# A change to a kernel

A Trainium2 kernel in raw Bass. Each change is traced through the code before it is run; then its result is given, and at the end why.

## The inputs

From the reference program:

~~~python
kernel_name = 'mk_prb_d2_jaxref_r8_a70e6d'
~~~

The reference program's inputs, by name, type and shape:

~~~text
L0_attn_x: float32 [16, 512, 128]
L0_attn_norm_w: float32 [128]
L0_attn_Wq: float32 [128, 128]
L0_attn_Wk: float32 [128, 64]
L0_attn_Wv: float32 [128, 64]
L0_attn_Wo: float32 [128, 128]
L0_attn_gate: float32 []
L0_attn_log_temperature: float32 []
L0_ffn_Wr: float32 [128, 16]
L0_ffn_br: float32 [16]
L0_ffn_W1: float32 [16, 128, 256]
L0_ffn_b1: float32 [16, 256]
L0_ffn_W2: float32 [16, 256, 128]
L0_ffn_b2: float32 [16, 128]
L1_attn_w_q: float32 [128, 128]
L1_attn_w_k: float32 [128, 32]
L1_attn_w_v: float32 [128, 32]
L1_attn_w_o: float32 [128, 128]
L1_attn_g: float32 [128]
L1_ffn_router_w: float32 [8, 128]
L1_ffn_gate_w: float32 [8, 352, 128]
L1_ffn_up_w: float32 [8, 352, 128]
L1_ffn_down_w: float32 [8, 128, 352]
~~~

## The kernel

This version passes the check below. Parts that the changes do not touch are left out, as marked.

~~~python
from contextlib import ExitStack
import numpy as np
import concourse.bass as bass
from concourse import mybir
F32 = mybir.dt.float32
BF16 = mybir.dt.bfloat16
U32 = mybir.dt.uint32
ALU = mybir.AluOpType
ACT = mybir.ActivationFunctionType
AX = mybir.AxisListType.X
P = 128
D = 128
NB, L = 16, 512
T = NB * L
NT = L // P
# ... lines 16 to 30 left out
class Chain:
    def __init__(self, eng, sem, per, passed_count=None):
        self.eng, self.sem, self.per, self.passed = eng, sem, per, passed_count
    def at(self, b):
        self.base, self.n = b * self.per, 0
    def link(self, ins):
        self.n += 1
        ins.then_inc(self.sem, 1)
        self.eng.wait_ge(self.sem, self.base + self.n)
    def link_apart(self, ins):
        self.n += 1
        ins.then_inc(self.sem, 1)
        self.eng.wait_ge(self.sem, self.base + self.n)
# ... lines 44 to 46 left out
def passed(eng, count):
    eng.sem_inc(count, 1)
# ... lines 49 to 59 left out
    def sb(name, shape, dt=F32):
        return ctx.enter_context(nc.sbuf_tensor(name, shape, dt))
# ... lines 62 to 68 left out
def setup(nc, k, i):
    with ExitStack() as ctx:
        sb, ps, sem = allocators(nc, ctx)
# ... lines 72 to 78 left out
        with nc.Block() as block:
# ... lines 80 to 109 left out
            def _(dve):
# ... lines 111 to 121 left out
                nc.vector.tensor_scalar(k.temp[:, 2:3], k.temp[:, 1:2], -1.0, 80.0, ALU.mult, ALU.add).then_inc(dve_made, 1)
                dve.wait_ge(dve_made, 2)
                nc.vector.tensor_scalar(k.temp[:, 3:4], k.temp[:, 2:3], 0.0, None, ALU.min)
def layer0_attention(nc, k, x_d, base_d, meta_d, xs_d):
    with ExitStack() as ctx:
        sb, ps, sem = allocators(nc, ctx)
# ... lines 128 to 171 left out
        x_used, stats_ready, rstd_ready, xn_ready = sem("a_x_used"), sem("a_stats"), sem("a_rstd_r"), sem("a_xn_r")
        xT_ps, xT_sb, proj_ps, prj_sb, sq_ready = sem("a_xT_ps"), sem("a_xT_sb"), sem("a_proj"), sem("a_prj_sb"), sem("a_sq_r")
        ss_ready, fac_ready, qkv_ready = sem("a_ss_r"), sem("a_fac_r"), sem("a_qkv_r")
        qT_ps, qT_sb, kT_ps, kT_sb = sem("a_qT_ps"), sem("a_qT_sb"), sem("a_kT_ps"), sem("a_kT_sb")
        oh_ready, rank_ps, rank_used, dl_ready, el_ready, meta_ready = (
# ... lines 177 to 191 left out
        with nc.Block() as block:
            @block.sync
            def _(sp):
                def load(b, i, p):
                    sp.wait_ge(x_used, b + 1)
                    passed(sp, k.passed_sp)
                    sp.dma_start(x[:, p], x_d[bass.ds(b * L, L), :].rearrange("(t p) d -> p t d", p=P)).then_inc(x_in[p], 16)
# ... lines 199 to 217 left out
            def _(dve):
                pro = Chain(dve, dve_pro, PRO_DVE_A, k.passed_dve)
                main = Chain(dve, dve_main, 1, k.passed_dve)
                def prologue(b, i, p):
# ... lines 222 to 235 left out
                    last.then_inc(xn_ready, 1)
                    dve.wait_ge(xn_ready, b + 1)
                    dve.wait_ge(wo_used, b + 1)
                    nc.vector.scalar_tensor_tensor(xs[:, p], xn[:, p], 2.0, x[:, p], ALU.mult, ALU.add).then_inc(x_used, 1)
                    dve.wait_ge(sq_ready, b + 1)
                    nc.vector.tensor_reduce(ss[:].rearrange("p t h -> p (t h)"), sq[:], AX, ALU.add).then_inc(ss_ready, 1)
# ... lines 242 to 261 left out
                    nc.vector.tensor_tensor(dl[:], mx8[:, :, 1], mx8[:, :, 0], ALU.subtract).then_inc(dl_ready, 1)
# ... lines 263 to 268 left out
                    nc.vector.tensor_tensor(ohb[:], oh[:, 0], oh[:, 1], ALU.add).then_inc(oh_ready, 1)
# ... lines 270 to 276 left out
                    last.then_inc(rank_used, 1)
                    dve.wait_ge(rank_used, b + 1)
# ... lines 279 to 294 left out
                    last.then_inc(kT_sb, 1)
                    pro.end()
                def finish(b, i, p):
# ... lines 298 to 304 left out
                    nc.vector.scalar_tensor_tensor(bs[:, p].rearrange("p t d -> p (t d)"), ps_t[:], k.gate[:, 0:1],
                                                   xs[:, p].rearrange("p t d -> p (t d)"), ALU.mult, ALU.add).then_inc(wo_used, 1)
# ... lines 307 to 317 left out
            def _(pool):
                pro = Chain(pool, pool_pro, PRO_POOL_A, k.passed_pool)
                def norms(b, i, p):
                    pro.at(b)
                    pool.wait_ge(stats_ready, b + 1)
                    pool.wait_ge(xn_ready, b)
# ... lines 324 to 344 left out
                def scatter(b, i, p):
                    pool.wait_ge(meta_ready, b + 1)
                    passed(pool, k.passed_pool)
                    for c in range(2):
                        for t in range(NT):
                            nc.gpsimd.indirect_dma_start(
                                xs_d, bass.IndirectOffsetOnAxis(ap=meta[:, p, c * NT + t:c * NT + t + 1], axis=0),
                                xn[:, p, t, :], None).then_inc(scattered[p], 16)
# ... lines 353 to 359 left out
                def body(b, bn, i_n, p_n):
                    norms(bn, i_n, p_n)
                    for u in range(6):
                        mask(b, u)
                    factors(bn, i_n, p_n)
                    mask(b, 6)
                    mask(b, 7)
                    scatter(bn, i_n, p_n)
# ... lines 368 to 379 left out
            def _(act):
                def xT_copy(b):
                    act.wait_ge(xT_ps, b + 1)
                    act.wait_ge(proj_ps, NT * b)
                    nc.scalar.activation(xnT[:], ps_t[:], ACT.Copy).then_inc(xT_sb, 1)
                def prj_copy(b, t):
                    act.wait_ge(proj_ps, NT * b + t + 1)
                    if t == 0:
                        act.wait_ge(qkv_ready, b)
                        act.wait_ge(oh_ready, b)
                    nc.scalar.activation(prj[:, t, :], ps_p[:, 0:PRJ0], ACT.Copy).then_inc(prj_sb, 1)
                def squares(b):
                    act.wait_ge(prj_sb, NT * (b + 1))
# ... lines 393 to 395 left out
                def qT_copy(b, p):
                    act.wait_ge(qT_ps, b + 1)
                    act.wait_ge(pv_tile, NT * (b + 1))
                    nc.scalar.activation(qT[:, p, :], ps_t[:], ACT.Copy).then_inc(qT_sb, 1)
# ... lines 400 to 410 left out
                def body(b, bn, pn):
# ... lines 412 to 440 left out
            def _(pe):
# ... lines 442 to 445 left out
                def xT(b, p):
                    pe.wait_ge(xn_ready, b + 1)
                    pe.wait_ge(wo_used, b + 1)
                    transposes(xn[:, p], xT_ps)
                def project(b, t):
                    pe.wait_ge(xT_sb, b + 1)
                    pe.wait_ge(prj_sb, NT * b + t)
                    nc.tensor.matmul(ps_p[:, 0:PRJ0], xnT[:, t * P:(t + 1) * P], k.w0[:], start=True, stop=True).then_inc(proj_ps, 1)
                def ranks(b):
                    pe.wait_ge(oh_ready, b + 1)
                    pe.wait_ge(rank_used, b)
                    pe.wait_ge(prj_sb, NT * (b + 1))
                    flat = ohb[:].rearrange("p t e -> p (t e)")
                    nc.tensor.matmul(ps_p[:, RT:RT + NT * E0], k.tri[:], flat, start=True, stop=True)
                    nc.tensor.matmul(ps_p[:, RT + NT * E0:RT + 2 * NT * E0], k.ones_b[:], flat, start=True, stop=True).then_inc(rank_ps, 1)
                def qT_(b):
                    pe.wait_ge(qkv_ready, b + 1)
                    pe.wait_ge(xT_sb, b + 1)
                    transposes(qn, qT_ps)
                def kT_(b):
                    pe.wait_ge(qT_sb, b + 1)
                    transposes(kn, kT_ps)
                def scores(b, p, u):
                    kt, pr = u // 2, u % 2
                    if u == 0:
                        pe.wait_ge(qT_sb, b + 1)
                        pe.wait_ge(kT_sb, b + 1)
# ... lines 473 to 490 left out
                def output(b, kT_batches):
                    pe.wait_ge(norm_done, b + 1)
                    pe.wait_ge(kT_sb, kT_batches)
                    for t in range(NT):
                        last = nc.tensor.matmul(ps_t[:, t * P:(t + 1) * P], attnT[:, t * P:(t + 1) * P], k.wo0[:], start=True, stop=True)
                    last.then_inc(wo_ps, 1)
                def body(b, p, bn, pn):
# ... lines 498 to 546 left out
        sb, _, sem = allocators(nc, ctx)
# ... lines 548 to 568 left out
def group_table(nc, k, run, n_exp, n_grp, n_slots, xs_d, meta_d, name):
    spare = n_exp * REG
    steps = T // GRP
    with ExitStack() as ctx:
        sb, ps, sem = allocators(nc, ctx)
# ... lines 574 to 580 left out
        before = sb(name + "_before", [P, n_exp])
# ... lines 582 to 590 left out
        first = sb(name + "_first", [P, n_exp])
# ... lines 592 to 596 left out
        with nc.Block() as block:
# ... lines 598 to 610 left out
            def _(dve):
# ... lines 612 to 651 left out
                nc.vector.tensor_tensor(meta[:, :, 0:n_slots], slot[:], total[:].rearrange("p (b s) -> p b s", b=NB),
                                        ALU.add).then_inc(meta_new, 1)
def expert_ffn(nc, k, layer, xs_d, ys_d, w_d, name):
# ... lines 655 to 661 left out
    with ExitStack() as ctx:
        sb, ps, sem = allocators(nc, ctx)
# ... lines 664 to 675 left out
        xT_ps, xT_sb, h_ps, g_sb, h_sb, y_ps, y_sb = (sem(f"{name}_{n}") for n in ("xT_ps", "xT_sb", "h_ps", "g_sb", "h_sb", "y_ps", "y_sb"))
        with nc.Block() as block:
            @block.sync
            def _(sp):
                def load(j, i, q):
                    row = sp.value_load(k.table[0:1, bass.ds(j, 1), 0], min_val=0, max_val=rows)
                    wrow = sp.value_load(k.table[0:1, bass.ds(j, 1), 1], min_val=0, max_val=(n_exp - 1) * P)
                    if not (isinstance(i, int) and i == 0):
                        sp.wait_ge(y_sb, j - NBUF + 1)
                    sp.dma_start(x[:, q], xs_d[bass.ds(row, GRP), :].rearrange("(t p) d -> p t d", p=P)).then_inc(x_in[q], 16)
                    sp.dma_start(w[:, q], w_d[bass.ds(wrow, P), :]).then_inc(w_in[q], 16)
# ... lines 687 to 719 left out
            def _(pe):
                def rows_of(j, i, q):
                    pe.wait_ge(x_in[q], 16 * (i + 1))
                    if not isinstance(j, int) or j >= 2:
                        pe.wait_ge(xT_sb, j - 1)
# ... lines 725 to 727 left out
                def up(j, i, q):
                    pe.wait_ge(w_in[q], 16 * (i + 1))
                    pe.wait_ge(xT_sb, j + 1)
# ... lines 731 to 771 left out
            def _(dve):
                def rows_of(j, i, q):
                    dve.wait_ge(xT_ps, j + 1)
                    if not isinstance(j, int) or j >= 2:
                        dve.wait_ge(h_ps, chunks * (j - 1))
                    nc.vector.tensor_copy(xT[:, q % 2, :], ps_x[q % 2][:, 0:GRP]).then_inc(xT_sb, 1)
                def up(j, i, q):
                    if not gated:
                        return
                    if not isinstance(j, int) or j >= 2:
# ... lines 782 to 786 left out
                def down(j, i, q):
# ... lines 788 to 792 left out
                    else:
                        b2 = w[:, q, wcols - D:wcols].unsqueeze(1).to_broadcast([P, GT, D])
                        dve.wait_ge(w_in[q], 16 * (i + 1))
                        nc.vector.tensor_tensor(y[:, q], src, b2, ALU.add).then_inc(y_sb, 1)
# ... lines 797 to 801 left out
PRO_DVE_C, LN_DVE_C, LN_POOL_C = 9, 1, 8
def batch(i, o):
    return 2 * i + o, i + o // 2, o % 2
def layer1_attention(nc, k, ys_d, base_d, meta_d, rf_d, base2_d, meta2_d, xs2_d):
    HL = KV1
    with ExitStack() as ctx:
        sb, ps, sem = allocators(nc, ctx)
        xb = sb("c_xb", [P, 2, NT, D])
        mt = sb("c_mt", [P, 2, 4 * NT], U32)
# ... lines 811 to 817 stand in the diff
        tmp4 = sb("c_tmp4", [P, 3, NT])
        rstd = sb("c_rstd", [P, NT])
        r2 = sb("c_r2", [P, 2, NT])
# ... lines 821 to 825 left out
        q32 = sb("c_q32", [P, L])
        qr = sb("c_qr", [P, L])
        qp = sb("c_qp", [P, 3, L], BF16)
# ... lines 829 to 843 left out
        sall = sb("c_sall", [P, NT, D])
        sT = sb("c_sT", [P, L])
        sx = sb("c_sx", [P, NT, D])
# ... lines 847 to 866 left out
        (comb_done, stats_ready, rstd_ready, xn_ready, xr_ready, xT_ps, xT_sb, proj_ps, prj_sb, qk_ready, v_ready,
         kT_ps, kT_sb, kr_ready, km_ready, kl_ready, kb_ready, qT_ps, qT_sb, qr_ready, qm_ready, ql_ready) = sems(
            "comb", "stats_r", "rstd_r", "xn_r", "xr_r", "xT_ps", "xT_sb", "proj", "prj_sb", "qk_r", "v_r",
            "kT_ps", "kT_sb", "kr_r", "km_r", "kl_r", "kb_r", "qT_ps", "qT_sb", "qr_r", "qm_r", "ql_r")
        (mx_ps, mx_done, mt_ps, sh_ready, s_ps, exp_done, pv, ov_sb, ot_ps, ot_sb, sT_ps, sT_sb, wo_ps, wo_sb,
         sx_ready, oh_ready, rank_ps, rank_used, slot_ready, const_in) = sems(
            "mx_ps", "mx_done", "mt_ps", "sh_r", "s_ps", "exp", "pv", "ov_sb", "ot_ps", "ot_sb", "sT_ps", "sT_sb",
            "wo_ps", "wo_sb", "sx_r", "oh_r", "rank_ps", "rank_u", "slot_r", "const")
        dve_pro, dve_ln, dve_sh, dve_ot, pool_ln, made = sems("dve_pro", "dve_ln", "dve_sh", "dve_ot", "pool_ln", "made")
        with nc.Block() as block:
# ... lines 877 to 890 left out
            def _(sp):
                sp.dma_start(rf[:], rf_d.rearrange("(t p) d -> p t d", p=P)).then_inc(const_in, 16)
                sp.wait_ge(made, 4)
# ... lines 894 to 908 stand in the diff
                def load(i, o):
                    b, h, p = batch(i, o)
                    if not (isinstance(b, int) and b < 2):
                        sp.wait_ge(comb_done, b - 1)
                        passed(sp, k.passed_sp)
                    sp.dma_start(xb[:, p], base_d[bass.ds(b * L, L), :].rearrange("(t p) d -> p t d", p=P)).then_inc(base_in[p], 16)
                    sp.dma_start(mt[:, p], meta_d[bass.ds(b * P, P), :]).then_inc(meta_in[p], 16)
                def k_stack(i, o):
# ... lines 917 to 921 left out
                    if not (isinstance(b, int) and b < 2):
# ... lines 923 to 929 left out
                def q_stack(i, o):
                    b, h, p = batch(i, o)
                    sp.wait_ge(ql_ready, b + 1)
                    passed(sp, k.passed_sp)
                    for t in range(TERMS):
                        sp.dma_start(qst[DH1 * t:DH1 * (t + 1), p], qp[:, t // 3, :]).then_inc(q_in[p], 16)
                def shift(i, o, g):
                    b, h, p = batch(i, o)
                    sp.wait_ge(sh_ready, 4 * b + g + 1)
# ... lines 939 to 942 left out
                def store_slots(i, o):
                    b, h, p = batch(i, o)
                    sp.wait_ge(slot_ready, b + 1)
                    passed(sp, k.passed_sp)
                    sp.dma_start(meta2_d[bass.ds(b * P, P), :], sl[:, p]).then_inc(meta2_out[p], 16)
                def store_base(i, o):
                    b, h, p = batch(i, o)
                    sp.wait_ge(wo_sb, b + 1)
# ... lines 951 to 973 stand in the diff
                shift(0, 0, 0)
                bodies(sp, body)
                store_base(0, NB - 1)
# ... lines 977 to 980 left out
            def _(pool):
                def gather(i, o):
                    b, h, p = batch(i, o)
                    pool.wait_ge(meta_in[p], 16 * (h + 1))
                    if not (isinstance(b, int) and b < 2):
                        pool.wait_ge(comb_done, b - 1)
                    passed(pool, k.passed_pool)
                    for n in range(2 * NT):
                        nc.gpsimd.indirect_dma_start(
                            gy[:, p, n, :], None, ys_d,
                            bass.IndirectOffsetOnAxis(ap=mt[:, p, n:n + 1], axis=0)).then_inc(gathered[p], 16)
                def combine(ln, i, o):
                    b, h, p = batch(i, o)
                    ln.at(b)
# ... lines 995 to 997 left out
                    ln.link(nc.gpsimd.tensor_tensor(gy[:, p], gy[:, p], w, ALU.mult))
                    ln.link(nc.gpsimd.tensor_tensor(gsum[:], gy[:, p, 0:NT, :], gy[:, p, NT:2 * NT, :], ALU.add))
                    if not (isinstance(b, int) and b < 2):
                        pool.wait_ge(xr_ready, b - 1)
                    nc.gpsimd.tensor_tensor(x1[:, p], gsum[:], xb[:, p], ALU.add).then_inc(comb_done, 1)
                def norms(ln, i, o):
                    b, h, p = batch(i, o)
                    pool.wait_ge(stats_ready, b + 1)
                    pool.wait_ge(xn_ready, b)
                    if not (isinstance(b, int) and b < 2):
                        pool.wait_ge(prj_sb, NT * (b - 1))
                    passed(pool, k.passed_pool)
                    ln.link(nc.gpsimd.tensor_scalar(tmp4[:, 0], mv[:, :, 1], EPS_LN, None, ALU.add))
                    ln.link(nc.gpsimd.tensor_tensor(rstd[:], tmp4[:, 0], k.mhalf[:, 0:NT], ALU.pow))
                    ln.link(nc.gpsimd.tensor_tensor(tmp4[:, 1], rstd[:], rstd[:], ALU.mult))
                    ln.link_apart(nc.gpsimd.tensor_tensor(tmp4[:, 2], tmp4[:, 1], mv[:, :, 1], ALU.mult))
                    ln.link(nc.gpsimd.tensor_scalar(tmp4[:, 0], tmp4[:, 2], float(np.finfo(np.float32).eps), None, ALU.add))
                    ln.link(nc.gpsimd.tensor_tensor(r2[:, p], tmp4[:, 0], k.mhalf[:, 0:NT], ALU.pow))
                    nc.gpsimd.tensor_tensor(tmp4[:, 1], r2[:, p], r2[:, p], ALU.mult).then_inc(rstd_ready, 1)
                    ln.end()
                def rotate(i, o):
                    b, h, p = batch(i, o)
                    pool.wait_ge(prj_sb, NT * (b + 1))
# ... lines 1021 to 1023 left out
                                            rf[:].unsqueeze(3).to_broadcast([P, NT, DH1, H1]), ALU.mult)
                    kd = prj[:, :, D:D + 32].rearrange("p t (d h) -> p t d h", d=DH1)
                    for r in range(3):
                        last = nc.gpsimd.tensor_tensor(
# ... lines 1028 to 1050 stand in the diff
                    b, h, p = batch(i, o)
# ... lines 1052 to 1058 stand in the diff
                    passed(pool, k.passed_pool)
                    for t in range(NT):
                        nc.gpsimd.indirect_dma_start(
                            xs2_d, bass.IndirectOffsetOnAxis(ap=sl[:, p, t:t + 1], axis=0),
# ... lines 1063 to 1091 stand in the diff
                    pool.wait_ge(scattered[p], 16 * NT * (NB // 2))
            @block.scalar
            def _(act):
# ... lines 1095 to 1107 left out
                def xT_copy(i, o):
                    b, h, p = batch(i, o)
                    act.wait_ge(xT_ps, b + 1)
                    act.wait_ge(proj_ps, 2 * b)
                    nc.scalar.activation(xnT[:], ps_j[:], ACT.Copy).then_inc(xT_sb, 1)
                def prj_copy(i, o, pair):
                    b, h, p = batch(i, o)
                    act.wait_ge(proj_ps, 2 * b + pair + 1)
                    if pair == 0:
                        act.wait_ge(rstd_ready, b + 1)
                        act.wait_ge(v_ready, b)
                        act.wait_ge(oh_ready, b)
                    for t in (2 * pair, 2 * pair + 1):
                        nc.scalar.activation(prj[:, t, :], ps_j[:, t % 2 * PRJ1:(t % 2 + 1) * PRJ1], ACT.Copy,
                                             scale=r2[:, p, t:t + 1]).then_inc(prj_sb, 1)
                def kT_copy(i, o):
                    b, h, p = batch(i, o)
                    act.wait_ge(kT_ps, b + 1)
                    act.wait_ge(kb_ready, b)
                    act.wait_ge(kr_ready, b)
                    nc.scalar.activation(kh[:], ps_j[0:96, :], ACT.Copy)
                    nc.scalar.activation(k32[:], ps_j[0:96, :], ACT.Copy).then_inc(kT_sb, 1)
                def qT_copy(i, o):
                    b, h, p = batch(i, o)
                    _, hq, pq = batch(i, o + 1)
                    act.wait_ge(qT_ps, b + 1)
                    act.wait_ge(qr_ready, b)
                    if not (isinstance(b, int) and b < 1):
                        act.wait_ge(q_in[pq], 16 * TERMS * hq)
                    nc.scalar.activation(qp[:, 0, :], ps_j[:], ACT.Copy)
                    nc.scalar.activation(q32[:], ps_j[:], ACT.Copy).then_inc(qT_sb, 1)
                def sT_copy(i, o):
                    b, h, p = batch(i, o)
                    act.wait_ge(sT_ps, b + 1)
# ... lines 1142 to 1172 stand in the diff
            @block.vector
            def _(dve):
                def row_max(i, o, n):
                    b, h, p = batch(i, o)
                    g = n // 16
                    if n % 16 == 0 and not (isinstance(b, int) and 4 * b + g < 2):
# ... lines 1179 to 1181 left out
                def shifts(i, o, g):
                    b, h, p = batch(i, o)
                    dve.wait_ge(mt_ps, 4 * b + g + 1)
                    if not (isinstance(b, int) and 4 * b + g < 2):
# ... lines 1186 to 1189 left out
                    nc.vector.scalar_tensor_tensor(shb[:, g % 2, 1, :], src, -1.0, shb[:, g % 2, 0, :],
                                                   ALU.mult, ALU.subtract).then_inc(sh_ready, 1)
                def normalise(i, o, g):
# ... lines 1193 to 1195 left out
                    if g == 0:
                        dve.wait_ge(sx_ready, b)
# ... lines 1198 to 1200 left out
                    nc.vector.tensor_tensor(sall[:, :, 32 * g:32 * (g + 1)].rearrange("p t (h d) -> p t h d", h=HL),
                                            src[:, :, :, 0:DH1], rcp[:].unsqueeze(3).to_broadcast([P, NT, HL, DH1]),
                                            ALU.mult).then_inc(ot_sb, 1)
                def output(i, o):
                    b, h, p = batch(i, o)
                    dve.wait_ge(wo_ps, b + 1)
                    dve.wait_ge(sx_ready, b + 1)
                    dve.wait_ge(base2_out[p], 16 * h)
                    nc.vector.tensor_tensor(bs[:, p].rearrange("p t d -> p (t d)"), ps_j[:],
# ... lines 1210 to 1218 stand in the diff
                    dve.wait_ge(kl_ready, b)
                    nc.vector.tensor_copy(km[:], kr[:]).then_inc(km_ready, 1)
                def k_join(i, o):
                    b, h, p = batch(i, o)
                    _, hq, pq = batch(i, o + 1)
                    if not (isinstance(b, int) and b < 1):
                        dve.wait_ge(k_in[pq], 16 * 6 * hq)
                    dve.wait_ge(km_ready, b + 1)
                    dve.wait_ge(kT_sb, b + 1)
# ... lines 1228 to 1232 left out
                def q_mid(i, o):
                    b, h, p = batch(i, o)
                    dve.wait_ge(qr_ready, b + 1)
                    nc.vector.tensor_copy(qp[:, 1, :], qr[:]).then_inc(qm_ready, 1)
                pro = Chain(dve, dve_pro, PRO_DVE_C, k.passed_dve)
                def choose(i, o):
                    b, h, p = batch(i, o)
                    pro.at(b)
                    dve.wait_ge(prj_sb, NT * (b + 1))
# ... lines 1242 to 1254 left out
                def slots(i, o):
                    b, h, p = batch(i, o)
                    dve.wait_ge(rank_ps, b + 1)
                    for t in range(NT):
                        nc.vector.tensor_tensor(pos[:, t], ps_j[:, t * E1:(t + 1) * E1], k.run1[:], ALU.add)
                        last = nc.vector.tensor_tensor(k.run1[:], ps_j[:, (NT + t) * E1:(NT + t + 1) * E1], k.run1[:], ALU.add)
                        if t < NT - 1:
                            pro.link(last)
                    last.then_inc(rank_used, 1)
                    dve.wait_ge(rank_used, b + 1)
                    pro.link(nc.vector.tensor_tensor(ohp[:], oh[:], pos[:], ALU.mult))
                    pro.link(nc.vector.tensor_reduce(slotf[:], ohp[:], AX, ALU.add))
# ... lines 1267 to 1270 left out
                ln = Chain(dve, dve_ln, LN_DVE_C, k.passed_dve)
                def statistics(i, o):
                    b, h, p = batch(i, o)
                    ln.at(b)
                    dve.wait_ge(comb_done, b + 1)
                    dve.wait_ge(rstd_ready, b)
                    for t in range(NT):
                        last = nc.vector.bn_stats(stats[:, t, :], x1[:, p, t, :])
                    ln.link_apart(last)
# ... lines 1280 to 1282 left out
                    ln.end()
                def normal_rows(i, o):
# ... lines 1285 to 1287 left out
                    for t in range(NT):
                        last = nc.vector.tensor_scalar(xn[:, p, t, :], x1[:, p, t, :], mv[:, t, 0:1], rstd[:, t:t + 1],
                                                       ALU.subtract, ALU.mult)
                    last.then_inc(xn_ready, 1)
                def maxima(i, o, s, first):
                    m = s + 7
                    if m >= 16 and not flags(i, o)[1]:
                        return
# ... lines 1296 to 1337 stand in the diff
                        row_max(0, 0, 4 * m + j)
                    if m == 3:
                        shifts(0, 0, 0)
                bodies(dve, body)
                normalise(0, NB - 1, 3)
                output(0, NB - 1)
            @block.tensor
            def _(pe):
# ... lines 1346 to 1369 left out
                def score_max(i, o, n):
                    b, h, p = batch(i, o)
                    g, hl, qt = n // 16, n // 4 % 4, n % 4
                    if n == 0:
                        pe.wait_ge(k_in[p], 16 * 6 * (h + 1))
                        pe.wait_ge(q_in[p], 16 * TERMS * (h + 1))
# ... lines 1376 to 1511 stand in the diff
        sb, ps, sem = allocators(nc, ctx)
        xb = sb("o_xb", [P, NBUF, NT, D])
        sl = sb("o_sl", [P, NBUF, NT], U32)
# ... lines 1515 to 1519 left out
        with nc.Block() as block:
            @block.sync
            def _(sp):
                def load(b, i, q):
                    if not isinstance(i, int):
                        sp.wait_ge(added, b - NBUF + 1)
                        passed(sp, k.passed_sp)
                    sp.dma_start(sl[:, q], meta2_d[bass.ds(b * P, P), :]).then_inc(slot_in[q], 16)
                    sp.dma_start(xb[:, q], base2_d[bass.ds(b * L, L), :].rearrange("(t p) d -> p t d", p=P)).then_inc(base_in[q], 16)
                for q in range(NBUF):
                    load(q, 0, q)
                with sp.Fori(1, NB // NBUF) as i:
                    for q in range(NBUF):
                        load(NBUF * i + q, i, q)
            @block.gpsimd
            def _(pool):
                with pool.Fori(0, NB // NBUF) as i:
# ... lines 1537 to 1545 left out
            def _(dve):
                with dve.Fori(0, NB // NBUF) as i:
                    for q in range(NBUF):
# ... lines 1549 to 1551 left out
                        nc.vector.tensor_tensor(ob[:, q], gy[:, q], xb[:, q], ALU.add).then_inc(added, 1)
            @block.scalar
            def _(act):
                with act.Fori(0, NB // NBUF) as i:
# ... lines 1556 to 1628 left out
~~~

## The check

Each version is built for the chip and then run in the instruction-level simulator with its race detector on. The run must end, and the outputs must be finite and agree with the reference within bounds. A version can fail by a data race, a semaphore race, a deadlock, NaN or inf, wrong values, a read of memory that it has not written, or a refusal by the build. The simulator fills memory that was never written with NaN and refuses most reads of bytes that still belong to an earlier tile.

## Change 1, to the kernel above

~~~diff
--- before.py
+++ after.py
@@ -811,7 +811,7 @@
         gy = sb("c_gy", [P, 2, 2 * NT, D])
         gsum = sb("c_gsum", [P, NT, D])
         x1 = sb("c_x1", [P, 2, NT, D])
-        xr = sb("c_xr", [P, NT, D])
+        xr = sb("c_xr", [P, 2, NT, D])
         xn = sb("c_xn", [P, 2, NT, D])
         stats = sb("c_stats", [P, NT, 6])
         mv = sb("c_mv", [P, NT, 2])
@@ -894,15 +894,16 @@
                 sp.dma_start(kex[SROW:SROW + 2], ones2[:]).then_inc(const_in, 16)
                 sp.wait_ge(const_in, 32)
         def bodies(eng, body):
-            body(0, 0)
-            with eng.Fori(0, 6) as i:
+            for o in range(3):
+                body(0, o)
+            with eng.Fori(1, 6) as i:
                 body(i, 1)
                 body(i, 2)
             for o in range(13, NB):
                 body(0, o)
         def flags(i, o):
             static = isinstance(i, int)
-            return not (static and o == 0), not (static and o == NB - 1), not (static and o >= NB - 2)
+            return (not (static and o == 0), *(not (static and o >= NB - n) for n in (1, 2, 3)))
         with nc.Block() as block:
             @block.sync
             def _(sp):
@@ -951,23 +952,25 @@
                     passed(sp, k.passed_sp)
                     sp.dma_start(base2_d[bass.ds(b * L, L), :].rearrange("(t p) d -> p t d", p=P), bs[:, p]).then_inc(base2_out[p], 16)
                 def body(i, o):
-                    prev, nxt, nxt2 = flags(i, o)
-                    if nxt2:
-                        load(i, o + 2)
+                    prev, nxt, nxt2, nxt3 = flags(i, o)
+                    if nxt:
+                        k_stack(i, o + 1)
                     shift(i, o, 1)
+                    if nxt:
+                        q_stack(i, o + 1)
+                    if nxt3:
+                        load(i, o + 3)
+                    if nxt:
+                        store_slots(i, o + 1)
                     if prev:
                         store_base(i, o - 1)
-                    if nxt:
-                        k_stack(i, o + 1)
                     shift(i, o, 2)
-                    if nxt:
-                        q_stack(i, o + 1)
-                        store_slots(i, o + 1)
                     shift(i, o, 3)
                     if nxt:
                         shift(i, o + 1, 0)
                 load(0, 0)
                 load(0, 1)
+                load(0, 2)
                 k_stack(0, 0)
                 q_stack(0, 0)
                 store_slots(0, 0)
@@ -1028,23 +1031,24 @@
                             qk[:, :, D + 32 * r:D + 32 * (r + 1)].rearrange("p t (d h) -> p t d h", d=DH1), kd,
                             rf[:].unsqueeze(3).to_broadcast([P, NT, DH1, KV1]), ALU.mult)
                     last.then_inc(qk_ready, 1)
+                def v_rows(i, o):
+                    b, h, p = batch(i, o)
+                    pool.wait_ge(prj_sb, NT * (b + 1))
                     pool.wait_ge(pv, 16 * (b - 1) + 2 if not (isinstance(b, int) and b < 1) else 2)
                     passed(pool, k.passed_pool)
                     nc.gpsimd.tensor_copy(vp[:, p, :, :, 0:DH1],
                                           prj[:, :, D + 32:QKV1].rearrange("p t (h d) -> p t h d", h=KV1)).then_inc(v_ready, 1)
-                def k_parts(i, o):
+                def parts(i, o):
                     b, h, p = batch(i, o)
                     pool.wait_ge(kT_sb, b + 1)
                     pool.wait_ge(km_ready, b)
                     nc.gpsimd.tensor_tensor(kr[:], k32[:], kh[:], ALU.subtract).then_inc(kr_ready, 1)
+                    pool.wait_ge(qT_sb, b + 1)
+                    pool.wait_ge(qm_ready, b)
+                    nc.gpsimd.tensor_tensor(qr[:], q32[:], qp[:, 0, :], ALU.subtract).then_inc(qr_ready, 1)
                     pool.wait_ge(km_ready, b + 1)
                     pool.wait_ge(kb_ready, b)
                     nc.gpsimd.tensor_tensor(kl[:], kr[:], km[:], ALU.subtract).then_inc(kl_ready, 1)
-                def q_parts(i, o):
-                    b, h, p = batch(i, o)
-                    pool.wait_ge(qT_sb, b + 1)
-                    pool.wait_ge(qm_ready, b)
-                    nc.gpsimd.tensor_tensor(qr[:], q32[:], qp[:, 0, :], ALU.subtract).then_inc(qr_ready, 1)
                     pool.wait_ge(qm_ready, b + 1)
                     nc.gpsimd.tensor_tensor(qp[:, 2, :], qr[:], qp[:, 1, :], ALU.subtract).then_inc(ql_ready, 1)
                 def residual(i, o):
@@ -1052,7 +1056,7 @@
                     pool.wait_ge(ot_sb, 4 * (b + 1))
                     pool.wait_ge(xr_ready, b + 1)
                     pool.wait_ge(wo_sb, b)
-                    nc.gpsimd.tensor_tensor(sx[:], sall[:], xr[:], ALU.add).then_inc(sx_ready, 1)
+                    nc.gpsimd.tensor_tensor(sx[:], sall[:], xr[:, p], ALU.add).then_inc(sx_ready, 1)
                 def scatter(i, o):
                     b, h, p = batch(i, o)
                     pool.wait_ge(slot_ready, b + 1)
@@ -1063,29 +1067,33 @@
                             xn[:, p, t, :], None).then_inc(scattered[p], 16)
                 ln = Chain(pool, pool_ln, LN_POOL_C, k.passed_pool)
                 def body(i, o):
-                    prev, nxt, nxt2 = flags(i, o)
+                    prev, nxt, nxt2, nxt3 = flags(i, o)
+                    if nxt:
+                        parts(i, o + 1)
+                        v_rows(i, o + 1)
                     if prev:
                         residual(i, o - 1)
+                    if nxt2:
+                        combine(ln, i, o + 2)
                     if nxt:
-                        rotate(i, o + 1)
-                    if nxt2:
-                        gather(i, o + 2)
-                    if nxt:
-                        k_parts(i, o + 1)
-                        q_parts(i, o + 1)
                         scatter(i, o + 1)
                     if nxt2:
-                        combine(ln, i, o + 2)
                         norms(ln, i, o + 2)
+                    if nxt3:
+                        gather(i, o + 3)
+                    if nxt2:
+                        rotate(i, o + 2)
                 for o in range(2):
                     gather(0, o)
                 for o in range(2):
                     combine(ln, 0, o)
                     norms(ln, 0, o)
                 rotate(0, 0)
-                k_parts(0, 0)
-                q_parts(0, 0)
+                v_rows(0, 0)
+                parts(0, 0)
+                rotate(0, 1)
                 scatter(0, 0)
+                gather(0, 2)
                 bodies(pool, body)
                 residual(0, NB - 1)
                 for p in range(2):
@@ -1142,31 +1150,32 @@
                     act.wait_ge(wo_ps, b)
                     nc.scalar.activation(sT[:], ps_j[:], ACT.Copy).then_inc(sT_sb, 1)
                 def body(i, o):
-                    prev, nxt, nxt2 = flags(i, o)
+                    prev, nxt, nxt2, nxt3 = flags(i, o)
                     for s in range(16):
                         exps(i, o, s, 0)
-                        if s == 0 and nxt:
-                            xT_copy(i, o + 1)
-                        if s == 2 and nxt:
-                            prj_copy(i, o + 1, 0)
+                        if s == 11 and nxt2:
+                            xT_copy(i, o + 2)
+                        if s == 12 and nxt2:
+                            prj_copy(i, o + 2, 1)
+                        if s == 15 and nxt2:
+                            kT_copy(i, o + 2)
                         if s == 3 and prev:
                             sT_copy(i, o - 1)
-                        if s == 4 and nxt:
-                            kT_copy(i, o + 1)
                         if s == 0 and prev:
                             ov_copy(i, o - 1, 3)
                         if s > 0 and s % 4 == 0:
                             ov_copy(i, o, s // 4 - 1)
                         exps(i, o, s, 1)
-                        if s == 2 and nxt:
-                            prj_copy(i, o + 1, 1)
-                        if s == 4 and nxt:
-                            qT_copy(i, o + 1)
-                xT_copy(0, 0)
-                prj_copy(0, 0, 0)
-                prj_copy(0, 0, 1)
-                kT_copy(0, 0)
-                qT_copy(0, 0)
+                        if s == 11 and nxt2:
+                            prj_copy(i, o + 2, 0)
+                        if s == 15 and nxt2:
+                            qT_copy(i, o + 2)
+                for o in range(2):
+                    xT_copy(0, o)
+                    prj_copy(0, o, 0)
+                    prj_copy(0, o, 1)
+                    kT_copy(0, o)
+                    qT_copy(0, o)
                 bodies(act, body)
                 ov_copy(0, NB - 1, 3)
                 sT_copy(0, NB - 1)
@@ -1210,9 +1219,10 @@
                                             sx[:].rearrange("p t d -> p (t d)"), ALU.add).then_inc(wo_sb, 1)
                 def keep_x1(i, o):
                     b, h, p = batch(i, o)
-                    dve.wait_ge(sx_ready, b)
+                    if not (isinstance(b, int) and b < 2):
+                        dve.wait_ge(sx_ready, b - 1)
                     dve.wait_ge(comb_done, b + 1)
-                    nc.vector.tensor_copy(xr[:], x1[:, p]).then_inc(xr_ready, 1)
+                    nc.vector.tensor_copy(xr[:, p], x1[:, p]).then_inc(xr_ready, 1)
                 def k_mid(i, o):
                     b, h, p = batch(i, o)
                     dve.wait_ge(kr_ready, b + 1)
@@ -1296,42 +1306,43 @@
                     for j in (0, 1) if first else (2, 3):
                         row_max(i, o + m // 16, 4 * (m % 16) + j)
                 def body(i, o):
-                    prev, nxt, nxt2 = flags(i, o)
+                    prev, nxt, nxt2, nxt3 = flags(i, o)
                     for s in range(16):
                         maxima(i, o, s, True)
                         if s in (1, 5, 9):
                             shifts(i, o, s // 4 + 1)
+                        if s == 2 and nxt:
+                            choose(i, o + 1)
+                        if s == 4 and prev:
+                            output(i, o - 1)
+                        if s == 6 and nxt:
+                            keep_x1(i, o + 1)
+                        if s == 7 and nxt2:
+                            statistics(i, o + 2)
                         if s == 13 and nxt:
                             shifts(i, o + 1, 0)
-                        if s == 5 and nxt:
+                        maxima(i, o, s, False)
+                        if s == 0 and nxt:
                             k_mid(i, o + 1)
-                        maxima(i, o, s, False)
+                            q_mid(i, o + 1)
                         if s == 1 and prev:
                             normalise(i, o - 1, 3)
-                        if s == 3:
-                            if prev:
-                                output(i, o - 1)
-                            keep_x1(i, o)
+                        if s == 2 and nxt:
+                            k_join(i, o + 1)
                         if s == 4 and nxt:
-                            choose(i, o + 1)
+                            slots(i, o + 1)
                         if s in (5, 9, 13):
                             normalise(i, o, s // 4 - 1)
-                        if s == 6 and nxt:
-                            k_join(i, o + 1)
-                            q_mid(i, o + 1)
-                        if s == 7 and nxt:
-                            slots(i, o + 1)
-                        if s == 11 and nxt2:
-                            statistics(i, o + 2)
-                        if s == 14 and nxt2:
+                        if s == 9 and nxt2:
                             normal_rows(i, o + 2)
                 for o in range(2):
                     statistics(0, o)
                     normal_rows(0, o)
                 choose(0, 0)
                 k_mid(0, 0)
+                q_mid(0, 0)
                 k_join(0, 0)
-                q_mid(0, 0)
+                keep_x1(0, 0)
                 slots(0, 0)
                 for m in range(7):
                     for j in range(4):
@@ -1376,136 +1387,134 @@
                     pe.wait_ge(mx_done, 64 * b + n + 1)
                     nc.tensor.matmul(ps_mx[n % 2][:], qst[:, p, HL * g + hl, qt * P:(qt + 1) * P], kmx[:, p, hl, :],
                                      start=True, stop=True).then_inc(mx_ps, 1)
-                def maxima(i, o, s, first):
+                def maximum(i, o, s, j):
                     m = s + 7
-                    if m >= 16 and not flags(i, o)[1]:
-                        return
-                    for j in (0, 1) if first else (2, 3):
+                    if m < 16 or flags(i, o)[1]:
                         score_max(i, o + m // 16, 4 * (m % 16) + j)
                 def transposes(src, done):
                     for t in range(NT):
                         last = nc.tensor.transpose(ps_j[:, t * P:(t + 1) * P], src(t), k.ident[:])
                     last.then_inc(done, 1)
-                def x_rows(i, o):
-                    b, h, p = batch(i, o)
+                def x_rows(free, i, o):
+                    b, h, p = batch(i, o)
+                    pe.wait_ge(*free)
                     pe.wait_ge(xn_ready, b + 1)
                     transposes(lambda t: xn[:, p, t, :], xT_ps)
-                def project(i, o, pair):
-                    b, h, p = batch(i, o)
+                    return xT_sb, b + 1
+                def project(free, i, o, pair):
+                    b, h, p = batch(i, o)
+                    pe.wait_ge(*free)
                     pe.wait_ge(xT_sb, b + 1)
                     for t in (2 * pair, 2 * pair + 1):
                         last = nc.tensor.matmul(ps_j[:, t % 2 * PRJ1:(t % 2 + 1) * PRJ1], xnT[:, t * P:(t + 1) * P], k.w1[:],
                                                 start=True, stop=True)
                     last.then_inc(proj_ps, 1)
-                def k_columns(i, o):
-                    b, h, p = batch(i, o)
+                    return prj_sb, NT * b + 2 * (pair + 1)
+                def k_columns(free, i, o):
+                    b, h, p = batch(i, o)
+                    pe.wait_ge(*free)
                     pe.wait_ge(qk_ready, b + 1)
                     transposes(lambda t: qk[:, t, P:2 * P], kT_ps)
-                def q_columns(i, o):
+                    return kT_sb, b + 1
+                def q_columns(free, i, o):
+                    b, h, p = batch(i, o)
+                    pe.wait_ge(*free)
+                    pe.wait_ge(qk_ready, b + 1)
                     transposes(lambda t: qk[:, t, 0:P], qT_ps)
-                def ranks(i, o):
-                    b, h, p = batch(i, o)
+                    return qT_sb, b + 1
+                def ranks(free, i, o):
+                    b, h, p = batch(i, o)
+                    pe.wait_ge(*free)
                     pe.wait_ge(oh_ready, b + 1)
                     flat = ohb[:].rearrange("p t e -> p (t e)")
                     nc.tensor.matmul(ps_j[:, 0:NT * E1], k.tri[:], flat, start=True, stop=True)
                     nc.tensor.matmul(ps_j[:, NT * E1:2 * NT * E1], k.ones_b[:], flat, start=True, stop=True).then_inc(rank_ps, 1)
-                def max_columns(i, o, g):
-                    b, h, p = batch(i, o)
+                    return rank_used, b + 1
+                def max_columns(free, i, o, g):
+                    b, h, p = batch(i, o)
+                    pe.wait_ge(*free)
                     pe.wait_ge(mx_done, 16 * (4 * b + g + 1) + 2)
                     nc.tensor.transpose(ps_j[:, 0:P], mx[:, g % 2, :], k.ident[:]).then_inc(mt_ps, 1)
-                def token_rows(i, o, g):
-                    b, h, p = batch(i, o)
+                    return sh_ready, 4 * b + g + 1
+                def token_rows(free, i, o, g):
+                    b, h, p = batch(i, o)
+                    pe.wait_ge(*free)
                     pe.wait_ge(ov_sb, 4 * b + g + 1)
                     transposes(lambda t: ov[:, t * P:(t + 1) * P], ot_ps)
-                def s_rows(i, o):
-                    b, h, p = batch(i, o)
+                    return ot_sb, 4 * b + g + 1
+                def s_rows(free, i, o):
+                    b, h, p = batch(i, o)
+                    pe.wait_ge(*free)
                     pe.wait_ge(ot_sb, 4 * (b + 1))
                     transposes(lambda t: sall[:, t, :], sT_ps)
-                def s_project(i, o):
-                    b, h, p = batch(i, o)
+                    return sT_sb, b + 1
+                def s_project(free, i, o):
+                    b, h, p = batch(i, o)
+                    pe.wait_ge(*free)
                     pe.wait_ge(sT_sb, b + 1)
                     for t in range(NT):
                         last = nc.tensor.matmul(ps_j[:, t * P:(t + 1) * P], sT[:, t * P:(t + 1) * P], k.wo1[:],
                                                 start=True, stop=True)
                     last.then_inc(wo_ps, 1)
+                    return wo_sb, b + 1
                 def body(i, o):
-                    prev, nxt, nxt2 = flags(i, o)
-                    b, n = batch(i, o)[0], batch(i, o + 1)[0]
+                    prev, nxt, nxt2, nxt3 = flags(i, o)
+                    b = batch(i, o)[0]
+                    free = (qT_sb, b + 2) if nxt else (ot_sb, 4 * b - 1)
                     for s in range(16):
+                        maximum(i, o, s, 0)
                         scores(i, o, s, 0)
-                        if s == 0 and nxt:
-                            pe.wait_ge(*((ot_sb, 4 * b - 1) if prev else (sh_ready, 1)))
-                            x_rows(i, o + 1)
-                        if s == 1:
-                            pe.wait_ge(*((xT_sb, n + 1) if nxt else (ot_sb, 4 * b - 1)))
-                            max_columns(i, o, 1)
-                        if s == 2 and nxt:
-                            pe.wait_ge(*((ot_sb, 4 * b) if prev else (sh_ready, 2)))
-                            project(i, o + 1, 0)
+                        if s in (1, 5, 9):
+                            free = max_columns(free, i, o, s // 4 + 1)
                         if s == 3 and prev:
-                            pe.wait_ge(*((prj_sb, NT * (n + 1)) if nxt else (ot_sb, 4 * b)))
-                            s_rows(i, o - 1)
+                            free = s_rows(free, i, o - 1)
                         if s == 4 and nxt:
-                            pe.wait_ge(*((wo_sb, b) if prev else (prj_sb, NT * (n + 1))))
-                            k_columns(i, o + 1)
-                        if s == 5:
-                            pe.wait_ge(*((qT_sb, n + 1) if nxt else (wo_sb, b)))
-                            max_columns(i, o, 2)
-                        if s == 7 and nxt:
-                            pe.wait_ge(ot_sb, 4 * b + 1)
-                            ranks(i, o + 1)
-                        if s == 9:
-                            pe.wait_ge(*((rank_used, n + 1) if nxt else (ot_sb, 4 * b + 1)))
-                            max_columns(i, o, 3)
+                            free = ranks(free, i, o + 1)
+                        if s == 11 and nxt2:
+                            free = x_rows(free, i, o + 2)
+                        if s == 12 and nxt2:
+                            free = project(free, i, o + 2, 1)
                         if s == 13 and nxt:
-                            pe.wait_ge(ot_sb, 4 * b + 2)
-                            max_columns(i, o + 1, 0)
-                        maxima(i, o, s, True)
+                            free = max_columns(free, i, o + 1, 0)
+                        if s == 15 and nxt2:
+                            free = k_columns(free, i, o + 2)
+                        maximum(i, o, s, 1)
                         if s > 0:
                             values(i, o, s - 1)
                         elif prev:
                             values(i, o - 1, 15)
+                        maximum(i, o, s, 2)
                         scores(i, o, s, 1)
                         if s == 1 and prev:
-                            pe.wait_ge(sh_ready, 4 * b + 2)
-                            token_rows(i, o - 1, 3)
-                        if s == 2 and nxt:
-                            pe.wait_ge(prj_sb, NT * n + 2)
-                            project(i, o + 1, 1)
+                            free = token_rows(free, i, o - 1, 3)
                         if s == 3 and prev:
-                            s_project(i, o - 1)
-                        if s == 4 and nxt:
-                            pe.wait_ge(kT_sb, n + 1)
-                            q_columns(i, o + 1)
-                        if s in (5, 9):
-                            pe.wait_ge(sh_ready, 4 * b + s // 4 + 2)
-                            token_rows(i, o, s // 4 - 1)
-                        if s == 13:
-                            pe.wait_ge(*((sh_ready, 4 * b + 5) if nxt else (ot_sb, 4 * b + 2)))
-                            token_rows(i, o, 2)
-                        maxima(i, o, s, False)
-                x_rows(0, 0)
-                project(0, 0, 0)
-                pe.wait_ge(prj_sb, 2)
-                project(0, 0, 1)
-                pe.wait_ge(prj_sb, NT)
-                k_columns(0, 0)
-                pe.wait_ge(kT_sb, 1)
-                q_columns(0, 0)
-                pe.wait_ge(qT_sb, 1)
-                ranks(0, 0)
+                            free = s_project(free, i, o - 1)
+                        if s in (5, 9, 13):
+                            free = token_rows(free, i, o, s // 4 - 1)
+                        if s == 11 and nxt2:
+                            free = project(free, i, o + 2, 0)
+                        if s == 15 and nxt2:
+                            free = q_columns(free, i, o + 2)
+                        maximum(i, o, s, 3)
+                def columns(free, o):
+                    free = x_rows(free, 0, o)
+                    free = project(free, 0, o, 0)
+                    free = project(free, 0, o, 1)
+                    free = k_columns(free, 0, o)
+                    return q_columns(free, 0, o)
+                free = columns((xn_ready, 1), 0)
+                free = ranks(free, 0, 0)
                 for m in range(7):
                     for j in range(4):
                         score_max(0, 0, 4 * m + j)
                     if m == 3:
-                        pe.wait_ge(rank_used, 1)
-                        max_columns(0, 0, 0)
+                        free = max_columns(free, 0, 0, 0)
+                columns(free, 1)
                 bodies(pe, body)
                 values(0, NB - 1, 15)
-                pe.wait_ge(ot_sb, 4 * NB - 1)
-                token_rows(0, NB - 1, 3)
-                s_rows(0, NB - 1)
-                s_project(0, NB - 1)
+                free = token_rows((ot_sb, 4 * NB - 1), 0, NB - 1, 3)
+                free = s_rows(free, 0, NB - 1)
+                s_project(free, 0, NB - 1)
 def output_rows(nc, k, ys2_d, base2_d, meta2_d, out_d):
     NBUF = 4
     with ExitStack() as ctx:
~~~

### Trace

1. Hunks in order.
   - `xr` becomes `[P, 2, NT, D]`.
   - `bodies` runs batches 0, 1, 2 statically, then `Fori(1, 6)` with o = 1, 2 (b = 3..12), then 13..15. `flags` gains `nxt3`.
   - SP: `k_stack`/`q_stack` move earlier, `load` runs three batches ahead, and the prologue adds `load(0, 2)`.
   - Pool: `v_rows` is split from `rotate`, `parts` merges the k and q parts, `residual` reads `xr[:, p]`, and `gather` is at o+3 and `rotate` at o+2.
   - Act: the column copies move to o+2 at s = 11, 12, 15.
   - DVE: `keep_x1` uses `xr[:, p]`, and `choose`, `output`, `keep_x1`, `statistics`, `slots`, `k_mid`, `k_join`, `q_mid` and `normal_rows` move.
   - PE: `maximum` is issued one score at a time, and users of `ps_j` pass a `free` pair along.

2. Loop cover. `batch(i, o)` gives b = 2i+o. i = 1 gives 3, 4 and i = 5 gives 11, 12. With 0..2 and 13..15 all sixteen batches occur once. `nxt` fails at 15, `nxt2` from 14 and `nxt3` from 13, so the last `load`/`gather` is for 15. `flags(i, o)[1]` is still `nxt`.

3. `xr` slots. `keep_x1(b)` overwrites the copy of b-2 and waits `sx_ready, b - 1`, which is `residual(b-2)` finished. The copy in `x1[:, p]` is guarded by `xr_ready, b - 1` in `combine`; `normal_rows(b-2)` precedes `keep_x1(b-2)` on DVE. For b = 2, `combine` needs `xr_ready` 1, given by the prologue's `keep_x1(0, 0)`. The growth is one NT*D*4 = 2 KiB per partition; the total cannot be formed from the printed lines.

4. Loads three ahead. `load(b+3)` waits `comb_done, b + 2`, so `combine(b+1)` has read that slot of `xb`, and its gathers have used `mt`. `load(0, 2)` waits `comb_done` 1, for which Pool needs only loads 0 and 1. `gather(0, 2)` waits `meta_in[0]` at 32 and `comb_done` 1. Both are supplied.

5. `prj` and `qk`, single buffers. `prj_copy(b+2, pair 0)` waits `v_ready, b+2`; `v_rows(b+1)` follows `rotate(b+1)` in Pool's program, with `oh_ready` covering DVE's reader. `rotate(b+2)` overwrites `qk` after `parts(b+1)` waited `qT_sb, b+2`, hence after both transposes of b+1. In `v_rows`, the threshold 2 for batch 0 implies a seed of 2 on `pv`, the pattern `mx_done` also shows; 16*(b-1)+2 then covers batch b-2. The seeding lines are left out.

6. Prologue. PE runs `columns(…, 0)`, `ranks`, 28 scores with `max_columns(0,0,0)` after m = 3, then `columns(free, 1)` with free = (`sh_ready`, 1). Act's `qT_copy(0, 1)` needs `q_in[0]` at 16*TERMS from `q_stack(0, 0)`. `kT_copy(0, 1)` needs `kb_ready` 1; no printed line increments it, but `k_join(0, 0)` is the apparent producer. DVE's order `k_mid`, `q_mid`, `k_join` matches Pool's kr, qr, kl, ql. Nothing circular appears.

7. The `free` chain between bodies. Body b ends with `q_columns(b+2)` returning (`qT_sb`, b+3); body b+1 starts with (`qT_sb`, (b+1)+2), the same. Body 14 ends with `token_rows(14, 2)`, giving (`ot_sb`, 59), and body 15 starts with 4*15-1 = 59. The tail uses 63 after `token_rows(15, 2)`. The thresholds agree.

8. PE against DVE inside one s. `score_max(n)` waits `mx_done, 64 * b + n + 1`; with the seed of 2 this is row maximum n-2 finished, two halves of `ps_mx[n % 2]`. DVE's `row_max(n)` must in turn wait for score n; its wait stands in left-out lines, but it consumes exactly the score that increments `mx_ps`. PE order at s: score j=0, `scores(…, 0)`, early job, score j=1, `values`, score j=2, `scores(…, 1)`, late job, score j=3. DVE order: row maxima j=0,1, early job, row maxima j=2,3, late job. Therefore a PE early job at s can rely only on DVE work through the late job of s-1 and row maximum j=0 of s, because row maximum j=1 of s needs a score PE issues after that early job. A PE late job may rely on DVE's early job of the same s.

9. Apply this to s = 1. `max_columns(b, 1)` needs row maxima through n = 31, all of s = 0: satisfied. `token_rows(b-1, 3)` is late and needs `sh_ready` 4b+2 from DVE's early `shifts`: satisfied.

10. s = 3 and 4 with b = 1, the first body having both `prev` and `nxt`. Late at s = 3, `free = s_project(free, i, o - 1)` returns `wo_sb, b + 1` for batch 0, that is (`wo_sb`, 1). Early at s = 4, `free = ranks(free, i, o + 1)` runs `pe.wait_ge(*free)`, so PE stops until `wo_sb` is 1. Who increments it? Only `output(0)` on DVE, now at `if s == 4 and prev: output(i, o - 1)`, which sits after `maxima(i, o, s, True)`.

11. That `maxima` at s = 4 has m = 11 and reads scores n = 44 and 45. PE has issued `maximum(i, o, 4, 0)`, n = 44, before `ranks`. Score 45 comes from `maximum(i, o, s, 1)`, after `ranks`. DVE therefore finishes row maximum 44 and waits for 45, while PE waits for `wo_sb`. Could another engine release either? `wo_sb` is raised by `output` alone, and `mx_ps` only by PE's scores. TensorE matmuls keep program order according to the Trainium skill's tensor engine page, and its queue order puts score 45 behind the wait. The cycle closes. The removed code had `output` late at s = 3 and `k_columns` waiting `(wo_sb, b)` early at s = 4, which obeyed step 8.

12. Body 0 escapes: with `prev` false, free at s = 4 is (`sh_ready`, 2) from `max_columns(0, 0, 1)`.

13. Some of the remaining places. s = 5: free (`rank_used`, b+2) comes from `slots`, late at s = 4, in time. s = 11: `x_rows` needs `normalise(b, 1)` and `normal_rows(b+2)`, both late at s = 9. s = 12: pair 1 follows `prj_copy` pair 0 at s = 11. s = 13: row maxima through s = 12 suffice. s = 15: `k_columns` needs `rotate(b+2)`, which follows the copies of s = 12. None of these hangs.

14. Weighing. No earlier race or wrong slot was found. The cycle in steps 10 and 11 does not depend on timing and is met in body 1 at s = 4, before any output is complete. The forecast is a deadlock between PE at `ranks` and DVE at the second row maximum.

Verdict before the run: it deadlocks (chance of passing: 4 in 100).

### Result

The version deadlocked.

~~~text
DeadlockException: Deadlock detected!
simulate(): machine quiescent with 6 timeline(s) still parked — deadlock:
  Core 0: DVE waits for PE, PE waits for DVE.
  The program has branches, so an instruction said to be still to come may never run.
  Core 0: DVE is stuck at I-6172 (TensorReduce, kernel.py:1190): c_mx_ps (Sem217) is 109 and must be >= 110. PE I-8664 (Matmult, kernel.py:1388) would add 1, but comes 3 instructions after I-8660, where PE is stuck; 402 more instructions would add to it.
  Core 0: PE is stuck at I-8660 (EventSemaphore, just before kernel.py:1430): c_wo_sb (Sem230) is 0 and must be >= 1. DVE I-6176 (TensorTensor, kernel.py:1218) would add 1, but comes 2 instructions after I-6172, where DVE is stuck; 7 more instructions would add to it.
  Core 0: SP is stuck at I-3220 (EventSemaphore, just before kernel.py:948): c_slot_r (Sem235) is 2 and must be >= 3. DVE I-6200 (TensorCopy, kernel.py:1279) would add 1, but comes 16 instructions after I-6172, where DVE is stuck; 5 more instructions would add to it.
  Core 0: PL is stuck at I-3889 (EventSemaphore, just before kernel.py:1065): c_slot_r (Sem235) is 2 and must be >= 3. DVE I-6200 (TensorCopy, kernel.py:1279) would add 1, but comes 16 instructions after I-6172, where DVE is stuck; 5 more instructions would add to it.
  Core 0: ACT is stuck at I-4608 (EventSemaphore, just before kernel.py:1115): c_pv (Sem223) is 21 and must be >= 22. PE I-8669 (Matmult, kernel.py:1378) would add 1, but comes 7 instructions after I-8660, where PE is stuck; 108 more instructions would add to it.
~~~

## Trying a fix

Steps 10 and 11 found it: PE at `ranks` needs `c_wo_sb` 1, while DVE, before `output`, needs `c_mx_ps` 110, two seeds plus 64+44 scores. `output` must precede `ranks` without needing score 45; late s = 3 supplies that and keeps `ranks` at s = 4.

~~~diff
--- before.py
+++ after.py
@@ -1314,6 +1314,4 @@
                         if s == 2 and nxt:
                             choose(i, o + 1)
-                        if s == 4 and prev:
-                            output(i, o - 1)
                         if s == 6 and nxt:
                             keep_x1(i, o + 1)
@@ -1330,4 +1328,6 @@
                         if s == 2 and nxt:
                             k_join(i, o + 1)
+                        if s == 3 and prev:
+                            output(i, o - 1)
                         if s == 4 and nxt:
                             slots(i, o + 1)
~~~

PE issues `s_project` and the last score of s = 3 before `ranks`, so DVE can reach `output` and raise `wo_sb`. Its `sx_ready` needs `normalise(b-1, 3)` from s = 1 and Pool work on parts from s = 0, all earlier. No count or allocation changes. The risk is a race or wait in left-out lines that body 1 hid; the other printed users of `ps_j` agree in order, so a pass is likely. Chance of passing: 88 in 100.

The patched version passed the check.

The run confirms that `output` late at s = 3 removes the deadlock, and no further fault showed; the patched version was not run on a chip. The patch cures the fault and gives up the change's new place for `output`, a line that was itself the fault. One correction: "two seeds plus 64+44 scores" is false. `c_mx_ps` counts scores, so 110 is 64 + 46, with score n = 45 as the last.

## Why change 1 failed

The rule comes from the code: an in-order engine cannot wait for work that needs one of its own later instructions. Before the change `output` ran late at s = 3, before the row maxima of s = 4.

A chip would hang as well (not run). The Trainium skill's PSUM page says matmuls start and complete in program order and VectorE is strict FIFO, and its hang page lists unsatisfiable waits as a cause.

The trace in hindsight. The forecast of the trace was right. Steps 10 and 11 decided it, on the order rule of step 8. Step 5 inferred a seed of 2 on `pv` from left-out lines. The message agrees: 2 + 16 for batch 0 + 3 for batch 1 is 21. Step 6 guessed that `k_join` raises `kb_ready`; the run passed the prologue, so something raised it. Step 12 holds: c_slot_r is 2, so `slots` ran for batches 0 and 1. The failing run stopped in body 1 and left the later places of step 13 open for that body and those after it; the patched version ran through them and passed.

To carry over. When jobs are reordered inside interleaved loops of two in-order engines, list each engine's order within one step and check that no wait depends on the other engine passing a point that needs an instruction queued behind that wait. Do it for each kind of body, including the first in which both the previous-batch and next-batch jobs run, since body 0 can escape.
